# A change to a kernel

A Trainium2 kernel in Tile for eight cores. Each change is traced through the code before it is run; then its result is given, and at the end why.

## The inputs

From the reference program:

~~~python
kernel_name = 'mk_prb_d1_jaxref_r4_f24f47'
~~~

The reference program's inputs, by name, type and shape, before any split over the cores:

~~~text
L0_attn_x: bfloat16 [16, 1024, 256]
L0_attn_w_qkv: bfloat16 [768, 256]
L0_attn_b_qkv: bfloat16 [768]
L0_attn_w_out: bfloat16 [256, 256]
L0_attn_b_out: bfloat16 [256]
L0_ffn_base_w: bfloat16 [256, 256]
L0_ffn_base_b: bfloat16 [256]
L0_ffn_lora_A: bfloat16 [256, 8]
L0_ffn_lora_B: bfloat16 [8, 8, 256]
L0_ffn_router_w: bfloat16 [8, 256]
L0_ffn_router_b: bfloat16 [8]
~~~

## The kernel

This version passes the check below.

~~~python
from collections import deque
from contextlib import ExitStack
from itertools import islice
import ml_dtypes
import numpy as np
import concourse.bass as bass
from concourse import mybir
F32 = mybir.dt.float32
BF = mybir.dt.bfloat16
AF = mybir.ActivationFunctionType
ALU = mybir.AluOpType
AX = mybir.AxisListType
PSUM = bass.MemoryType.PSUM
T, D, H, DH = 1024, 256, 16, 16
NBLK = T // 128
RC_MAX = 1e25
RC_MIN = 1e-25
SWAP32 = [i ^ 1 for i in range(32)]
def input_shard_spec():
    return {"L0_attn_x": (("core_a", "core_b", "hbm"), None, None)}
def _rope_tables():
    inv = (1.0 / 10000.0 ** (np.arange(0, DH, 2, dtype=np.float32) / np.float32(DH))).astype(np.float32)
    ang = np.arange(T, dtype=np.float32)[None, :] * inv[:, None]
    cos, sin = np.cos(ang), np.sin(ang)
    ct = np.zeros((128, T), np.float32)
    st = np.zeros((128, T), np.float32)
    for p in range(128):
        i = (p % DH) // 2
        ct[p] = cos[i]
        st[p] = -sin[i] if p % 2 == 0 else sin[i]
    return ct.astype(ml_dtypes.bfloat16), st.astype(ml_dtypes.bfloat16)
def head_of(g, i):
    t, v = g // 2, g % 2
    return 8 * t + 2 * i + v
class K:
    pass
def kernel(tc, ins, outs):
    nc = tc.nc
    out = outs[0]
    x = ins["L0_attn_x"]
    ct_np, st_np = _rope_tables()
    ct_d = nc.inline_tensor(ct_np, name="rope_cos")
    st_d = nc.inline_tensor(st_np, name="rope_sin")
    id_d = nc.inline_tensor(np.eye(128, dtype=np.float32).astype(ml_dtypes.bfloat16), name="ident")
    msk = np.zeros((128, 2), np.float32)
    for p in range(128):
        msk[p, (p // DH) % 2] = 1.0
    mk_d = nc.inline_tensor(msk, name="headmask")
    ET = mybir.EngineType
    with (
        tc.tile_pool(name="const", bufs=1) as cp,
        ExitStack() as wstack,
        nc.allow_low_precision(reason="bf16 activations"),
        tc.manual_schedule(engines={ET.PE, ET.Activation, ET.DVE, ET.Pool, ET.SP}),
    ):
        wp = wstack.enter_context(tc.tile_pool(name="work", bufs=2))
        ppool = wstack.enter_context(tc.tile_pool(name="pp", bufs=7))
        psA = wstack.enter_context(tc.tile_pool(name="psA", bufs=1, space=PSUM))
        pstack = wstack.enter_context(ExitStack())
        ps = K()
        def open_psum(ns, nm):
            pstack.close()
            ps.S = pstack.enter_context(tc.tile_pool(name=f"psS{ns}", bufs=ns, space=PSUM, reuse_waits="tile"))
            ps.M = pstack.enter_context(tc.tile_pool(name=f"psM{nm}", bufs=nm, space=PSUM, reuse_waits="tile"))
        def mtile(shape, dt):
            return ps.M.tile(shape, dt, name="M")
        open_psum(2, 3)
        xs = cp.tile([128, 16, D], BF, name="xs")
        xv = x.rearrange("b (k p) f -> p (b k) f", p=128)
        wq_raw = cp.tile([128, 6, D], BF, name="wq_raw")
        wqv = ins["L0_attn_w_qkv"].rearrange("(t p) d -> p t d", p=128)
        ident = cp.tile([128, 128], BF, name="ident")
        ct = cp.tile([128, T], BF, name="ct")
        st = cp.tile([128, T], BF, name="st")
        hm = cp.tile([128, 2], F32, name="hm")
        bqk_b = cp.tile([128, 4], BF, name="bqk_b")
        bv = cp.tile([128, D], BF, name="bv")
        br = cp.tile([128, 8], BF, name="br")
        wo_raw = cp.tile([128, 2, D], BF, name="wo_raw")
        bw_raw = cp.tile([128, 2, D], BF, name="bw_raw")
        AR = cp.tile([128, 2, 16], BF, name="AR")
        rw_raw = cp.tile([8, D], BF, name="rw_raw")
        Bm_raw = cp.tile([64, D], BF, name="Bm_raw")
        bo2 = cp.tile([1, 2, D], BF, name="bo2")
        nc.gpsimd.memset(ident[:], 1.0)
        nc.gpsimd.affine_select(
            ident[:], ident[:], pattern=[[1, 128]], compare_op=ALU.is_equal, fill=0.0, base=0, channel_multiplier=-1
        )
        nc.sync.dma_start(out=xs[:, 0:2, :], in_=xv[:, 0:2, :])
        nc.scalar.dma_start(out=xs[:, 2:4, :], in_=xv[:, 2:4, :])
        nc.sync.dma_start(out=wq_raw[:, 0:4, :], in_=wqv[:, 0:4, :])
        nc.scalar.dma_start(out=wq_raw[:, 4:6, :], in_=wqv[:, 4:6, :])
        nc.sync.dma_start(out=ct[:], in_=ct_d[:, :])
        with nc.allow_non_contiguous_dma(reason="tiny bias"):
            nc.scalar.dma_start(
                out=bqk_b[:], in_=ins["L0_attn_b_qkv"][0:512].rearrange("(t p) -> p t", p=128)
            )
        nc.sync.dma_start(out=xs[:, 4:8, :], in_=xv[:, 4:8, :])
        nc.sync.dma_start(out=st[:], in_=st_d[:, :])
        nc.scalar.dma_start(out=hm[:], in_=mk_d[:, :])
        nc.sync.dma_start(out=bv[:], in_=ins["L0_attn_b_qkv"][512:768].partition_broadcast(128))
        for c in range(2, 4):
            nc.sync.dma_start(out=xs[:, 4 * c : 4 * c + 4, :], in_=xv[:, 4 * c : 4 * c + 4, :])
        nc.sync.dma_start(out=wo_raw[:], in_=ins["L0_attn_w_out"].rearrange("(t p) d -> p t d", p=128))
        nc.sync.dma_start(out=bw_raw[:], in_=ins["L0_ffn_base_w"].rearrange("(t p) d -> p t d", p=128))
        nc.sync.dma_start(out=rw_raw[:], in_=ins["L0_ffn_router_w"][:, :])
        nc.sync.dma_start(out=AR[:, :, 0:8], in_=ins["L0_ffn_lora_A"].rearrange("(k p) r -> p k r", p=128))
        nc.sync.dma_start(out=Bm_raw[:], in_=ins["L0_ffn_lora_B"].rearrange("e r d -> (e r) d"))
        nc.sync.dma_start(out=br[:], in_=ins["L0_ffn_router_b"][:].partition_broadcast(128))
        nc.sync.dma_start(out=bo2[:, 0, :], in_=ins["L0_attn_b_out"][:].unsqueeze(0))
        nc.sync.dma_start(out=bo2[:, 1, :], in_=ins["L0_ffn_base_b"][:].unsqueeze(0))
        eps = 1e-5
        half = cp.tile([128, 4], F32, name="half")
        nc.gpsimd.memset(half[:], -0.5)
        B = []
        xnTa = cp.tile([128, 2, 2, T], BF, name="xnT")
        KTa = cp.tile([128, 4, T], BF, name="KT")
        Qa = cp.tile([128, 8, T], BF, name="Q")
        Va = cp.tile([128, 16, H, 32], BF, name="V")
        zTa = cp.tile([65, 2, T], BF, name="zT")
        for b in range(2):
            k = K()
            k.xnT = xnTa[:, b, :, :]
            k.mv = cp.tile([128, 8, 2], F32, name=f"mv{b}")
            k.rstd = cp.tile([128, 8], F32, name=f"rstd{b}")
            k.KT = [KTa[:, 2 * b + t, :] for t in range(2)]
            k.Q = [[Qa[:, 4 * b + 2 * t + v, :] for v in range(2)] for t in range(2)]
            k.V = Va[:, 8 * b : 8 * b + 8, :, :]
            k.zT = zTa[:, b, :]
            B.append(k)
        On = [cp.tile([128, 16, 32], BF, name=f"On{i}") for i in range(2)]
        mine = cp.tile([128, 15, D], BF, name="mine")
        every = cp.tile([128, 8, 15, D], BF, name="every")
        mine2 = cp.tile([128, 258], BF, name="mine2")
        every2 = cp.tile([128, 8, 258], BF, name="every2")
        rcs = cp.tile([128, 256], F32, name="rcs")
        rcn = [0]
        nc.gpsimd.memset(mine2[:, 256:258], 0.0)
        ones = cp.tile([128, 128], BF, name="ones")
        nc.gpsimd.memset(ones[:], 1.0)
        ext = cp.tile([128, 4], F32, name="ext")
        flag = cp.tile([1, 1], mybir.dt.int32, name="flag")
        WT = cp.tile([128, 2, 768], BF, name="WT")
        WTs = cp.tile([128, 2, 512], BF, name="WTs")
        bqk = cp.tile([128, 4], F32, name="bqk")
        bqks = cp.tile([128, 4], F32, name="bqks")
        baseT = cp.tile([128, 2, D], BF, name="baseT")
        Wo = cp.tile([128, 4, D], BF, name="Wo")
        Bm = cp.tile([65, D], BF, name="Bm")
        wpad = (
            wq_raw[:, 0:4, :]
            .rearrange("p a b -> p (a b)")
            .rearrange("p (n g i d) -> p n g i d", n=2, g=4, i=4)
        )
        def ln_stats(b, js):
            k = B[b]
            for j in js:
                stt = wp.tile([128, 6], F32, name="bn")
                nc.vector.bn_stats(stt[:], xs[:, 8 * b + j, :])
                nc.vector.bn_aggr(k.mv[:, j, :], stt[:])
        def ln_rstd(b, j0, n):
            k = B[b]
            vs = wp.tile([128, 4], F32, name="vs")
            nc.vector.tensor_scalar(vs[:, 0:n], k.mv[:, j0 : j0 + n, 1], eps, None, ALU.add)
            nc.gpsimd.tensor_tensor(k.rstd[:, j0 : j0 + n], vs[:, 0:n], half[:, 0:n], ALU.pow)
        def ln_apply(b, j, o):
            k = B[b]
            nc.vector.tensor_scalar(
                o, xs[:, 8 * b + j, :], k.mv[:, j, 0:1], k.rstd[:, j : j + 1], ALU.subtract, ALU.mult
            )
        XN = {}
        def ln_dve(b, j0, n):
            XN[b, j0] = xn = wp.tile([128, 4, D], BF, name="xn")
            for j in range(n):
                ln_stats(b, range(j0 + j, j0 + j + 1))
                if j == n - 1:
                    ln_rstd(b, j0, n)
                yield "d", 410
            yield "d", 410
            for j in range(0, n, 2):
                for jj in (j, j + 1):
                    ln_apply(b, j0 + jj, xn[:, jj, :])
                yield "d", 512
        def ln_late(b, j0):
            yield "d", 0
            for j in (0, 2):
                for jj in (j, j + 1):
                    ln_apply(b, j0 + jj, XN[b, j0][:, jj, :])
                yield "d", 512
        def ln_seg(b, j0, n):
            k = B[b]
            drive(dq, [("lnd", b, j0)])
            xn = XN[b, j0]
            pt = mtile([128, 2, 512], BF)
            for j in range(n):
                for kt in range(2):
                    nc.tensor.transpose(
                        pt[:, kt, 128 * j : 128 * j + 128], xn[:, j, 128 * kt : 128 * kt + 128], ident[:]
                    )
            nc.vector.tensor_copy(k.xnT[:, :, 128 * j0 : 128 * (j0 + n)], pt[:, :, 0 : 128 * n])
            yield "p", 280 * n
        def qk_mm(b, j0, n, t, isk, swapped, p):
            k = B[b]
            col = 128 * t + (256 if isk else 0)
            w = WTs if swapped else WT
            for kt in range(2):
                nc.tensor.matmul(
                    p,
                    lhsT=w[:, kt, col : col + 128],
                    rhs=k.xnT[:, kt, 128 * j0 : 128 * (j0 + n)],
                    start=kt == 0,
                    stop=kt == 1,
                )
        def qk_seg(b, j0, n, t, isk):
            k = B[b]
            bi = (2 if isk else 0) + t
            sl = slice(128 * j0, 128 * (j0 + n))
            w = 128 * n
            p1 = mtile([128, 512], F32)
            qk_mm(b, j0, n, t, isk, False, p1[:, 0:w])
            t1 = wp.tile([128, 512], BF, name="t1")
            nc.vector.scalar_tensor_tensor(
                t1[:, 0:w], p1[:, 0:w], bqk[:, bi : bi + 1], ct[:, sl], ALU.add, ALU.mult
            )
            yield "p", 170 * n
            p2 = mtile([128, 512], F32)
            qk_mm(b, j0, n, t, isk, True, p2[:, 0:w])
            t2 = wp.tile([128, 512], BF, name="t2")
            nc.vector.scalar_tensor_tensor(
                t2[:, 0:w], p2[:, 0:w], bqks[:, bi : bi + 1], st[:, sl], ALU.add, ALU.mult
            )
            if isk:
                nc.vector.tensor_tensor(k.KT[t][:, sl], t1[:, 0:w], t2[:, 0:w], ALU.add)
            else:
                nc.vector.tensor_tensor(t1[:, 0:w], t1[:, 0:w], t2[:, 0:w], ALU.add)
                for v in range(2):
                    nc.vector.tensor_scalar(k.Q[t][v][:, sl], t1[:, 0:w], hm[:, v : v + 1], None, ALU.mult)
            yield "p", 250 * n
        def v_early(b, j0):
            k = B[b]
            pt = mtile([128, 2, D], F32)
            for jj in range(2):
                j = j0 + jj
                for kt in range(2):
                    nc.tensor.matmul(
                        pt[:, jj, :],
                        lhsT=k.xnT[:, kt, 128 * j : 128 * j + 128],
                        rhs=WT[:, kt, 512:768],
                        start=kt == 0,
                        stop=False,
                    )
                nc.tensor.matmul(pt[:, jj, :], lhsT=ones[0:1, :], rhs=bv[0:1, :], start=False, stop=True)
            nc.scalar.copy(k.V[:, j0 : j0 + 2, :, 0:16], pt[:].rearrange("p j (h d) -> p j h d", h=H))
            yield "p", 600
        def v_pair(b, j0):
            k = B[b]
            pt = mtile([128, 2, D], F32)
            for jj in range(2):
                j = j0 + jj
                for kt in range(2):
                    nc.tensor.matmul(
                        pt[:, jj, :],
                        lhsT=k.xnT[:, kt, 128 * j : 128 * j + 128],
                        rhs=WT[:, kt, 512:768],
                        start=kt == 0,
                        stop=kt == 1,
                    )
            nc.vector.tensor_tensor(
                k.V[:, j0 : j0 + 2, :, 0:16],
                pt[:].rearrange("p j (h d) -> p j h d", h=H),
                bv[:].rearrange("p (h d) -> p h d", h=H).unsqueeze(1).broadcast_to([128, 2, H, DH]),
                ALU.add,
            )
            yield "p", 600
        def prep_pad():
            nc.gpsimd.memset(wpad, 0.0)
            for g in range(4):
                t, v = g // 2, g % 2
                src = wo_raw[:].rearrange("p n (t i v d) -> p n t i v d", t=2, i=4, v=2)[:, :, t, :, v, :]
                nc.gpsimd.tensor_copy(wpad[:, :, g, :, 0:16], src)
        def prep_base():
            nc.vector.tensor_scalar(Bm[0:64, :], Bm_raw[:], 2.0, None, ALU.mult)
            nc.vector.tensor_tensor(Bm[64:65, :], bo2[:, 0, :], bo2[:, 1, :], ALU.add)
            bps = mtile([128, 2, 512], BF)
            for kt in range(2):
                for n in range(2):
                    nc.tensor.transpose(
                        bps[:, kt, 128 * n : 128 * n + 128], bw_raw[:, n, 128 * kt : 128 * kt + 128], ident[:]
                    )
                nc.tensor.transpose(
                    bps[:, kt, 256:264], rw_raw[:, 128 * kt : 128 * kt + 128], ident[0:8, 0:8]
                )
            nc.vector.tensor_copy(baseT[:], bps[:, :, 0:256])
            nc.vector.tensor_copy(AR[:, :, 8:16], bps[:, :, 256:264])
            yield "p", 400
        def prep_wo():
            ops = mtile([128, 4, D], BF)
            for g in range(4):
                for n in range(2):
                    nc.tensor.transpose(
                        ops[:, g, 128 * n : 128 * n + 128],
                        wpad[:, n, g, :, :].rearrange("p i d -> p (i d)"),
                        ident[:],
                    )
            nc.vector.tensor_copy(Wo[:], ops[:])
            yield "p", 1100
        def ffn(b):
            k = B[b]
            pt = mtile([128, 8, 16], F32)
            for j in range(8):
                for kt in range(2):
                    nc.tensor.matmul(
                        pt[:, j, :],
                        lhsT=k.xnT[:, kt, 128 * j : 128 * j + 128],
                        rhs=AR[:, kt, :],
                        start=kt == 0,
                        stop=kt == 1,
                    )
            lg = wp.tile([128, 8, 8], F32, name="lg")
            mid = wp.tile([128, 8, 8], F32, name="mid")
            nc.vector.tensor_tensor(
                lg[:], pt[:, :, 8:16], br[:].unsqueeze(1).broadcast_to([128, 8, 8]), ALU.add
            )
            nc.vector.tensor_copy(mid[:], pt[:, :, 0:8])
            mx = wp.tile([128, 8], F32, name="mx")
            nc.vector.tensor_reduce(mx[:], lg[:], AX.X, ALU.max)
            nc.vector.tensor_tensor(lg[:], lg[:], mx[:].unsqueeze(2).broadcast_to([128, 8, 8]), ALU.subtract)
            yield "p", 500
            ge = wp.tile([128, 8, 8], F32, name="ge")
            nc.scalar.activation(ge[:], lg[:], AF.Exp)
            yield "d", 0
            sm = wp.tile([128, 8], F32, name="sm")
            nc.vector.tensor_reduce(sm[:], ge[:], AX.X, ALU.add)
            nc.vector.reciprocal(sm[:], sm[:])
            gb = wp.tile([128, 8, 8], BF, name="gb")
            nc.gpsimd.tensor_tensor(gb[:], ge[:], sm[:].unsqueeze(2).broadcast_to([128, 8, 8]), ALU.mult)
            z = wp.tile([128, 8, 64], BF, name="z")
            nc.gpsimd.tensor_tensor(
                z[:].rearrange("p j (e r) -> p j e r", e=8),
                gb[:].unsqueeze(3).broadcast_to([128, 8, 8, 8]),
                mid[:].unsqueeze(2).broadcast_to([128, 8, 8, 8]),
                ALU.mult,
            )
            yield "d", 0
            zp = mtile([64, 1024], BF)
            for j in range(8):
                nc.tensor.transpose(zp[:, 128 * j : 128 * j + 128], z[:, j, :], ident[:])
            nc.vector.tensor_copy(k.zT[0:64, :], zp[:])
            yield "p", 1100
        def oproj_mm(b, OT, j, pt, g0, g1):
            k = B[b]
            tk = slice(128 * j, 128 * j + 128)
            off = 128 * (j % 4)
            if g0 == 0:
                for kt in range(2):
                    nc.tensor.matmul(pt, lhsT=k.xnT[:, kt, tk], rhs=baseT[:, kt, :], start=kt == 0, stop=False)
                nc.tensor.matmul(pt, lhsT=k.zT[:, tk], rhs=Bm[:], start=False, stop=False)
            for g in range(g0, g1):
                nc.tensor.matmul(pt, lhsT=OT[g][:, off : off + 128], rhs=Wo[:, g, :], start=False, stop=g == 3)
        def oproj_out(b, j, pt):
            jj = 8 * b + j
            dst = mine[:, jj, :] if jj < 15 else mine2[:, 0:D]
            nc.vector.tensor_tensor(dst, pt, xs[:, jj, :], ALU.add)
        def oproj(b, OT, j, split=False):
            if any(o is OT for _, o in late):
                run_late()
            pt = mtile([128, D], F32)[:]
            oproj_mm(b, OT, j, pt, 0, 1)
            if split:
                yield "p", 640
            oproj_mm(b, OT, j, pt, 1, 4)
            oproj_out(b, j, pt)
            yield "p", 640
        ov = out.rearrange("(r b) (k p) f -> p r (b k) f", b=2, p=128)
        def send(cc, si, lo, n):
            inc = cc.remote_dma_broadcast_einops(
                every[:, :, lo : lo + n, :],
                mine[:, lo : lo + n, :],
                remote_sem=cc.sems[si],
                repeat="R p b f -> S p R b f",
            )
            cc.wait_inc(cc.sems[si], inc, acquire=[every[:, :, lo : lo + n, :]])
        def store(lo, n, engs):
            if n == 1:
                for r in (0, 4):
                    nc.sync.dma_start(out=ov[:, r : r + 4, lo, :], in_=every[:, r : r + 4, lo, :])
                return
            for r in range(8):
                engs[r % len(engs)].dma_start(out=ov[:, r, lo : lo + n, :], in_=every[:, r, lo : lo + n, :])
        HALVES = (slice(0, 64), slice(64, 128))
        def store_last(h):
            nc.sync.dma_start(out=ov[h, :, 15, :], in_=every2[h, :, 0:D])
        misc = deque()
        dq = deque()
        late = deque()
        def run_late():
            while late:
                late.popleft()[0]()
        def add(key, gen, q=None):
            (misc if q is None else q).append([key, gen])
        def step(q):
            try:
                return next(q[0][1])
            except StopIteration:
                q.popleft()
                return None
        def pump(np_):
            while misc and np_ > 0:
                r = step(misc)
                if r is None or r[0] == "d":
                    continue
                np_ -= 1
        def pump_d():
            while dq:
                if step(dq) is not None:
                    break
        def drive(q, keys):
            while any(m[0] in keys for m in q):
                step(q)
        def need(keys):
            drive(misc, keys)
        def drain(gen):
            for _ in gen:
                pass
        def slack(n):
            for _ in range(n):
                yield "w", 0
        SEGS = [[(0, 4), (4, 4)], [(0, 4), (4, 4)]]
        def add_seg(b, j0, n, what):
            for it in what:
                if it == "ln":
                    add(("ln", b, j0), ln_seg(b, j0, n))
                elif it[0] == "v":
                    for jj in range(0, n, 2):
                        add(("v", b, j0 + jj), v_pair(b, j0 + jj))
                else:
                    t = int(it[1])
                    add((it[0], b, j0, t), qk_seg(b, j0, n, t, it[0] == "k"))
        def keys_s(b, q0, w, t):
            r = []
            for j0, n in SEGS[b]:
                if 128 * j0 < q0 + w:
                    r.append(("k", b, j0, t))
                    if 128 * (j0 + n) > q0:
                        r.append(("q", b, j0, t))
            return r
        def keys_v(b, jmax):
            return [("v", b, j) for j in (0, 2, 4, 6) if j <= jmax]
        def units(q0, w, last=False):
            pcs = []
            for j in range((q0 + w) // 128):
                qs = max(q0, 128 * j)
                pcs.append((j, qs - q0, q0 + w - qs))
            res = []
            rest = pcs[::-1] if w == 128 else pcs[:]
            while rest:
                first = rest.pop(0)
                cur, tot = [first], first[2]
                while rest and tot + rest[0][2] <= 512 and not (last and len(rest) == 1):
                    tot += rest[0][2]
                    cur.append(rest.pop(0))
                co, lst = 0, []
                for (j, qo, ww) in cur:
                    lst.append((j, qo, co, ww))
                    co += ww
                res.append(lst)
            return res
        pend = deque()
        def flush_pv(n):
            while len(pend) > n:
                pend.popleft()()
        def normalize(acc, q0, w, OT, g):
            nb = w // 32
            t1 = wp.tile([128, 16, 32], F32, name="nt")
            nc.vector.transpose(t1[:, 0:nb, :].rearrange("p a b -> p (a b)"), acc[:, 0:w])
            rc = rcs[:, rcn[0] : rcn[0] + nb]
            rcn[0] += nb
            nc.vector.reciprocal(rc, t1[:, 0:nb, 16])
            o = On[g % 2]
            eng = nc.vector if q0 == 896 else nc.gpsimd
            eng.tensor_tensor(
                o[:, 0:nb, 0:16],
                t1[:, 0:nb, 0:16],
                rc.unsqueeze(2).broadcast_to([128, nb, 16]),
                ALU.mult,
            )
            if g not in OT:
                need(OT.get("after", ()))
                OT[g] = wp.tile([128, 512], BF, name=f"OT{g}")
            lo = q0 % 512
            def fin():
                nc.vector.transpose(OT[g][:, lo : lo + w], o[:, 0:nb, :].rearrange("p a b -> p (a b)"))
            run_late()
            if q0 == 896:
                fin()
            else:
                late.append((fin, OT))
        def group(b, q0, w, g, rate, OT):
            k = B[b]
            t, v = g // 2, g % 2
            need(keys_s(b, q0, w, t))
            spec = units(q0, w, q0 == 896 and g == 3)
            accbox = []
            nun = len(spec)
            for ui, pieces in enumerate(spec):
                W = sum(p[3] for p in pieces)
                Ps = []
                for pr in range(2):
                    heads = (2 * pr, 2 * pr + 1)
                    s = ps.S.tile([128, 2, 512], F32, name="S")
                    for (j, qo, co, ww) in pieces:
                        for hi, i in enumerate(heads):
                            nc.tensor.matmul(
                                s[:, hi, co : co + ww],
                                lhsT=k.KT[t][32 * i : 32 * i + 32, 128 * j : 128 * j + 128],
                                rhs=k.Q[t][v][32 * i : 32 * i + 32, q0 + qo : q0 + qo + ww],
                                start=True,
                                stop=True,
                                tile_position=(32 * i, 0),
                            )
                    P = ppool.tile([128, 2, 512], BF, name="P")
                    nc.scalar.activation(P[:, :, 0:W], s[:, :, 0:W], AF.Exp, scale=0.25)
                    for (j, qo, co, ww) in pieces:
                        if 128 * j >= q0:
                            nc.gpsimd.affine_select(
                                P[:, :, co : co + 128],
                                P[:, :, co : co + 128],
                                pattern=[[0, 2], [1, 128]],
                                compare_op=ALU.is_ge,
                                fill=0.0,
                                base=0,
                                channel_multiplier=-1,
                            )
                    Ps.append(P)
                def pv(ui=ui, pieces=pieces, Ps=Ps):
                    if ui == 0:
                        accbox.append(psA.tile([128, 512], F32, name="A"))
                    acc = accbox[0]
                    for pi, (j, qo, co, ww) in enumerate(pieces):
                        for i in range(4):
                            h = head_of(g, i)
                            nc.tensor.matmul(
                                acc[32 * i : 32 * i + 32, qo : qo + ww],
                                lhsT=k.V[:, j, h, :],
                                rhs=Ps[i // 2][:, i % 2, co : co + ww],
                                start=ui == 0 and pi == 0,
                                stop=ui == nun - 1 and pi == len(pieces) - 1,
                                tile_position=(0, 32 * i),
                                skip_group_check=True,
                            )
                    if ui == nun - 1:
                        normalize(acc, q0, w, OT, g)
                pv.norm = ui == nun - 1
                pv.v = keys_v(b, max(p[0] for p in pieces))
                pend.append(pv)
                if len(pend) > 2:
                    need(pend[0].v)
                    if pend[0].norm:
                        run_late()
                        flush_pv(2)
                        pump(rate.pop(0) if rate else 1)
                    else:
                        pump(rate.pop(0) if rate else 1)
                        run_late()
                        flush_pv(2)
                        pump_d()
                else:
                    for _ in range(4):
                        nc.tensor.matmul(warmA[:, 0:128], lhsT=ident[:], rhs=ident[:], start=True, stop=True)
                    pump(rate.pop(0) if rate else 1)
                    pump_d()
        def exact(fb, fps):
            flat = {
                "x": xnTa[:].rearrange("p b k t -> p (b k t)"),
                "k": KTa[:].rearrange("p n t -> p (n t)"),
                "q": Qa[:].rearrange("p n t -> p (n t)"),
                "v": Va[:].rearrange("p j h d -> p (j h d)"),
                "z": zTa[:].rearrange("p b t -> p (b t)"),
                "xs": xs[:].rearrange("p j f -> p (j f)"),
            }
            NM = 1920
            mk = fb.tile([128, NM], BF, name="mk")
            nc.gpsimd.memset(mk[:], 0.0)
            nc.gpsimd.affine_select(
                mk[:], mk[:], pattern=[[-1, NM]], compare_op=ALU.is_ge, fill=-1e30, base=896, channel_multiplier=1
            )
            O = fb.tile([128, 512], BF, name="fO")
            nc.gpsimd.memset(O[:], 0.0)
            res = fb.tile([128, 16 * D], BF, name="fres")
            with tc.For_i(0, 2, 1) as b, tc.For_i(0, 8, 1) as qb:
                with tc.For_i(0, 2, 1) as t:
                    kc = fb.tile([128, 1024], BF, name="fk")
                    nc.gpsimd.tensor_copy(kc[:], flat["k"][:, bass.ds(b * 2048 + t * 1024, 1024)])
                    with tc.For_i(0, 2, 1) as v:
                        qc = fb.tile([128, 128], BF, name="fq")
                        nc.gpsimd.tensor_copy(
                            qc[:], flat["q"][:, bass.ds(b * 4096 + t * 2048 + qb * 128 + v * 1024, 128)]
                        )
                        for i in range(4):
                            rows = slice(32 * i, 32 * i + 32)
                            sp = fps.tile([128, 1024], F32, name="fS")
                            for c0 in (0, 512):
                                nc.tensor.matmul(
                                    sp[:, c0 : c0 + 512],
                                    lhsT=qc[rows, :],
                                    rhs=kc[rows, c0 : c0 + 512],
                                    start=True,
                                    stop=True,
                                    tile_position=(32 * i, 0),
                                )
                            sb = fb.tile([128, 1024], F32, name="fs")
                            nc.vector.tensor_tensor(sb[:], sp[:], mk[:, bass.ds(qb * -128 + 896, 1024)], ALU.add)
                            nm = fb.tile([128, 1], F32, name="fm")
                            nc.vector.tensor_reduce(nm[:], sb[:], AX.X, ALU.max)
                            nc.vector.tensor_scalar(nm[:], nm[:], -0.25, None, ALU.mult)
                            P = fb.tile([128, 1024], BF, name="fP")
                            nc.scalar.activation(P[:], sb[:], AF.Exp, bias=nm[:], scale=0.25)
                            tp = fps.tile([128, 1024], BF, name="fT")
                            for j in range(8):
                                c = slice(128 * j, 128 * j + 128)
                                nc.tensor.transpose(tp[:, c], P[:, c], ident[:])
                            PT = fb.tile([128, 1024], BF, name="fPT")
                            nc.vector.tensor_copy(PT[:], tp[:])
                            op = fps.tile([128, 32], F32, name="fA")
                            for j in range(8):
                                nc.tensor.matmul(
                                    op[:],
                                    lhsT=PT[:, 128 * j : 128 * j + 128],
                                    rhs=flat["v"][:, bass.ds(b * 4096 + t * 256 + v * 32 + (512 * j + 64 * i), 32)],
                                    start=j == 0,
                                    stop=j == 7,
                                )
                            rc = fb.tile([128, 1], F32, name="fr")
                            nc.vector.reciprocal(rc[:], op[:, 16:17])
                            nc.vector.tensor_scalar(
                                O[:, bass.ds(t * 256 + v * 128 + 32 * i, 16)], op[:, 0:16], rc[:, 0:1], None, ALU.mult
                            )
                tp = fps.tile([128, 1024], BF, name="fT")
                for g in range(4):
                    c = slice(128 * g, 128 * g + 128)
                    nc.tensor.transpose(tp[:, c], O[:, c], ident[:])
                OTf = fb.tile([128, 512], BF, name="fOT")
                nc.vector.tensor_copy(OTf[:], tp[:, 0:512])
                rp = fps.tile([128, D], F32, name="fR")
                for kt in range(2):
                    nc.tensor.matmul(
                        rp[:],
                        lhsT=flat["x"][:, bass.ds(b * 2048 + qb * 128 + kt * 1024, 128)],
                        rhs=baseT[:, kt, :],
                        start=kt == 0,
                        stop=False,
                    )
                nc.tensor.matmul(
                    rp[:], lhsT=flat["z"][:, bass.ds(b * 1024 + qb * 128, 128)], rhs=Bm[:], start=False, stop=False
                )
                for g in range(4):
                    nc.tensor.matmul(
                        rp[:], lhsT=OTf[:, 128 * g : 128 * g + 128], rhs=Wo[:, g, :], start=False, stop=g == 3
                    )
                nc.vector.tensor_tensor(
                    res[:, bass.ds(b * 2048 + qb * 256, D)],
                    rp[:],
                    flat["xs"][:, bass.ds(b * 2048 + qb * 256, D)],
                    ALU.add,
                )
            nc.vector.tensor_copy(mine[:].rearrange("p j f -> p (j f)"), res[:, 0 : 15 * D])
            nc.vector.tensor_copy(mine2[:, 0:D], res[:, 15 * D :])
        k0 = B[0]
        xn0 = wp.tile([128, 4, D], BF, name="xn")
        ln_stats(0, range(2))
        ln_rstd(0, 0, 2)
        nc.gpsimd.tensor_copy(bqk[:], bqk_b[:])
        ln_stats(0, range(2, 4))
        ln_rstd(0, 2, 2)
        for j in range(4):
            ln_apply(0, j, xn0[:, j, :])
        nc.vector.stream_shuffle(bqks[:], bqk[:], SWAP32)
        nc.gpsimd.memset(k0.V[:, 0:4, :, 16:32], 1.0)
        for o in On:
            nc.gpsimd.memset(o[:], 0.0)
        nc.gpsimd.memset(k0.V[:, 4:8, :, 16:32], 1.0)
        nc.gpsimd.memset(B[1].V[:, :, :, 16:32], 1.0)
        for b in range(2):
            nc.gpsimd.memset(B[b].zT[64:65, :], 1.0)
        warm = mtile([128, 512], F32)
        def warmup(n):
            for _ in range(n):
                nc.tensor.matmul(warm[:, 0:128], lhsT=ident[:], rhs=ident[:], start=True, stop=True)
        wps = ps.S.tile([128, 2, 1024], BF, name="S")
        def wt_transpose(ts):
            for t in ts:
                for kt in range(2):
                    nc.tensor.transpose(
                        wps[:, kt, 128 * t : 128 * t + 128], wq_raw[:, t, 128 * kt : 128 * kt + 128], ident[:]
                    )
        def wt_evac(t):
            def two(ap):
                return ap[:, :, 0:512].rearrange("p k (s c) -> p k s c", s=2)[:, :, :, 128 * t : 128 * t + 128]
            nc.scalar.copy(two(WT), two(wps))
            sv = two(wps).rearrange("p k s (a two) -> p k s a two", two=2)
            dv = two(WTs).rearrange("p k s (a two) -> p k s a two", two=2)
            for kt in range(2):
                nc.scalar.copy(dv[:, kt, :, :, 0], sv[:, kt, :, :, 1])
                nc.scalar.copy(dv[:, kt, :, :, 1], sv[:, kt, :, :, 0])
        warmup(30)
        wt_transpose((0, 2, 1, 3))
        wt_evac(0)
        warmup(12)
        xp = [mtile([128, 2, 512], BF) for _ in range(2)]
        for hf in range(2):
            for j in range(2):
                for kt in range(2):
                    nc.tensor.transpose(
                        xp[hf][:, kt, 128 * j : 128 * j + 128],
                        xn0[:, 2 * hf + j, 128 * kt : 128 * kt + 128],
                        ident[:],
                    )
        for hf in range(2):
            nc.vector.tensor_copy(k0.xnT[:, :, 256 * hf : 256 * hf + 256], xp[hf][:, :, 0:256])
        ln_stats(0, [4, 5])
        wt_evac(1)
        warmup(3)
        wt_transpose((4, 5))
        nc.scalar.copy(WT[:, :, 512:768], wps[:, :, 512:768])
        s2 = ps.S.tile([128, 2, 512], F32, name="S")
        pq = [psA.tile([128, 512], F32, name="A")[:], mtile([128, 512], F32)[:]]
        pk = [mtile([128, 512], F32)[:], s2[:, 0, :]]
        for isk, (p1, p2) in ((False, pq), (True, pk)):
            qk_mm(0, 0, 4, 0, isk, False, p1)
            qk_mm(0, 0, 4, 0, isk, True, p2)
        t1q, t1k = (wp.tile([128, 512], BF, name="t1") for _ in range(2))
        t2q, t2k = (wp.tile([128, 512], BF, name="t2") for _ in range(2))
        ka, kb = slice(0, 128), slice(128, 512)
        nc.scalar.activation(t2q[:], pq[1], AF.Identity, bias=bqks[:, 0:1])
        for c in (ka, kb):
            nc.scalar.activation(t1k[:, c], pk[0][:, c], AF.Identity, bias=bqk[:, 2:3])
            nc.scalar.activation(t2k[:, c], pk[1][:, c], AF.Identity, bias=bqks[:, 2:3])
        nc.vector.scalar_tensor_tensor(t1q[:], pq[0], bqk[:, 0:1], ct[:, 0:512], ALU.add, ALU.mult)
        nc.vector.tensor_tensor(t2q[:], t2q[:], st[:, 0:512], ALU.mult)
        nc.vector.tensor_tensor(t1q[:], t1q[:], t2q[:], ALU.add)
        nc.vector.tensor_tensor(t1k[:, ka], t1k[:, ka], ct[:, ka], ALU.mult)
        nc.vector.tensor_tensor(t2k[:, ka], t2k[:, ka], st[:, ka], ALU.mult)
        nc.vector.tensor_scalar(k0.Q[0][0][:, 0:512], t1q[:], hm[:, 0:1], None, ALU.mult)
        nc.vector.tensor_tensor(k0.KT[0][:, ka], t1k[:, ka], t2k[:, ka], ALU.add)
        nc.vector.tensor_tensor(t1k[:, kb], t1k[:, kb], ct[:, kb], ALU.mult)
        nc.vector.tensor_tensor(t2k[:, kb], t2k[:, kb], st[:, kb], ALU.mult)
        nc.vector.tensor_tensor(k0.KT[0][:, kb], t1k[:, kb], t2k[:, kb], ALU.add)
        nc.vector.tensor_scalar(k0.Q[0][1][:, 0:512], t1q[:], hm[:, 1:2], None, ALU.mult)
        drain(v_early(0, 0))
        ln_stats(0, [6, 7])
        ln_rstd(0, 4, 4)
        XN[0, 4] = wp.tile([128, 4, D], BF, name="xn")
        open_psum(3, 1)
        warmA = psA.tile([128, 512], F32, name="A")
        with tc.collective(replica_groups=[list(range(8))], shared_outs=[every[:], every2[:]], sems=7) as cc:
            def run_chunk(b, q0, w, OT, rate, hook=None):
                for g in range(4):
                    group(b, q0, w, g, rate, OT)
                    if hook is not None:
                        hook(g)
            def send_item(key, si, lo, n, nw=2):
                def gen():
                    for _ in range(nw):
                        yield "w", 0
                    send(cc, si, lo, n)
                    store(lo, n, [nc.sync])
                    yield "d", 0
                add(key, gen())
            OTs = [{} for _ in range(4)]
            OTs[2]["after"] = [("o", 0, j) for j in range(4)]
            OTs[3]["after"] = [("o", 0, j) for j in range(4, 8)]
            add(("v", 0, 2), v_pair(0, 2))
            add_seg(0, 0, 4, ["k1", "q1"])
            add_seg(0, 4, 4, ["ln", "k0", "q0"])
            def hook0(g):
                if g == 1:
                    prep_pad()
            add(("lnd", 0, 4), ln_late(0, 4), dq)
            run_chunk(0, 0, 512, OTs[0], [], hook=hook0)
            add(("lnd", 1, 0), ln_dve(1, 0, 4), dq)
            add(("lnd", 1, 4), ln_dve(1, 4, 4), dq)
            def part(key, gen, n=1):
                add(key, islice(gen, n))
            f0 = ffn(0)
            add_seg(0, 4, 4, ["v"])
            add("prep", prep_base())
            add_seg(0, 4, 4, ["k1", "q1"])
            part(("ffn", 0), f0)
            add("prep", prep_wo())
            part(("ffn", 0), f0)
            add_seg(1, 0, 4, ["ln"])
            part(("ffn", 0), f0)
            add_seg(1, 0, 4, ["k0"])
            part(("ffn", 0), f0)
            for j in range(4):
                add(("o", 0, j), oproj(0, OTs[0], j))
            send_item(("s", 0), 0, 0, 4, 0)
            add_seg(1, 0, 4, ["q0", "v", "k1", "q1"])
            add_seg(1, 4, 4, ["ln"])
            run_chunk(0, 512, 512, OTs[1], [])
            f1 = ffn(1)
            def hook1(g):
                if g == 0:
                    for j in range(4, 8):
                        add(("o", 0, j), oproj(0, OTs[1], j))
                    send_item(("s", 1), 1, 4, 4, 0)
                    part(("ffn", 1), f1)
                    add_seg(1, 4, 2, ["v"])
                    part(("ffn", 1), f1)
                    add_seg(1, 6, 2, ["v"])
                    part(("ffn", 1), f1)
                    add_seg(1, 4, 4, ["k1", "q1"])
                    part(("ffn", 1), f1)
            add_seg(1, 4, 4, ["k0", "q0"])
            run_chunk(1, 0, 512, OTs[2], [], hook=hook1)
            def hook2(g):
                if g == 0:
                    for j in range(4):
                        add(("o", 1, j), oproj(1, OTs[2], j))
                    send_item(("s", 2), 2, 8, 4, 0)
            run_chunk(1, 512, 256, OTs[3], [], hook=hook2)
            def hook3(g):
                if g == 0:
                    add("w", slack(1))
                    for j in (4, 5):
                        add(("o", 1, j), oproj(1, OTs[3], j, True))
                    send_item(("s", 3), 3, 12, 2)
            run_chunk(1, 768, 128, OTs[3], [], hook=hook3)
            def hook4(g):
                if g == 0:
                    add("w", slack(1))
                    add(("o", 1, 6), oproj(1, OTs[3], 6, True))
                    send_item(("s", 4), 4, 14, 1)
            run_chunk(1, 896, 128, OTs[3], [], hook=hook4)
            need([m[0] for m in misc])
            NR = 252
            nc.vector.tensor_reduce(ext[:, 0:1], rcs[:, 0:NR], AX.X, ALU.max)
            nc.vector.tensor_reduce(ext[:, 1:2], rcs[:, 0:NR], AX.X, ALU.min)
            flush_pv(0)
            pt7 = mtile([128, D], F32)[:]
            oproj_mm(1, OTs[3], 7, pt7, 0, 4)
            nc.vector.tensor_reduce(ext[:, 2:3], rcs[:, NR:256], AX.X, ALU.max)
            nc.vector.tensor_reduce(ext[:, 3:4], rcs[:, NR:256], AX.X, ALU.min)
            nc.vector.tensor_tensor(ext[:, 0:1], ext[:, 0:1], ext[:, 2:3], ALU.max)
            nc.vector.tensor_tensor(ext[:, 1:2], ext[:, 1:2], ext[:, 3:4], ALU.min)
            nc.vector.tensor_scalar(ext[:, 2:3], ext[:, 0:1], RC_MAX, None, ALU.is_gt)
            nc.vector.scalar_tensor_tensor(mine2[:, 256:257], ext[:, 1:2], RC_MIN, ext[:, 2:3], ALU.is_lt, ALU.max)
            oproj_out(1, 7, pt7)
            incs = [
                cc.remote_dma_broadcast_einops(
                    every2[h, :, :], mine2[h, :], remote_sem=cc.sems[5 + i], repeat="R p f -> S p R f"
                )
                for i, h in enumerate(HALVES)
            ]
            for i, h in enumerate(HALVES):
                cc.wait_inc(cc.sems[5 + i], incs[i], acquire=[every2[h, :, :]])
                store_last(h)
        nc.vector.tensor_reduce(ext[:, 3:4], every2[:, :, 256], AX.X, ALU.max)
        fb16 = wp.tile([128, 1], BF, name="fb16")
        nc.vector.tensor_copy(fb16[:], ext[:, 3:4])
        fp = mtile([128, 512], F32)
        nc.tensor.matmul(fp[0:1, 0:1], lhsT=fb16[:], rhs=ones[:, 0:1], start=True, stop=True)
        nc.vector.tensor_copy(flag[:], fp[0:1, 0:1])
        wstack.close()
        unsafe = nc.values_load(flag[0:1, 0:1], min_val=0, max_val=128)
        with ExitStack() as fstack:
            fb = fstack.enter_context(tc.tile_pool(name="fb", bufs=2))
            fps = fstack.enter_context(tc.tile_pool(name="fps", bufs=1, space=PSUM))
            with tc.If(unsafe > 0):
                exact(fb, fps)
                with tc.collective(
                    replica_groups=[list(range(8))], shared_outs=[every[:], every2[:]], sems=2
                ) as cc:
                    inc = cc.remote_dma_broadcast_einops(
                        every[:], mine[:], remote_sem=cc.sems[0], repeat="R p b f -> S p R b f"
                    )
                    cc.wait_inc(cc.sems[0], inc, acquire=[every[:]])
                    inc = cc.remote_dma_broadcast_einops(
                        every2[:], mine2[:], remote_sem=cc.sems[1], repeat="R p f -> S p R f"
                    )
                    cc.wait_inc(cc.sems[1], inc, acquire=[every2[:]])
                store(0, 15, [nc.sync])
                for h in HALVES:
                    store_last(h)
~~~

## The check

Each version is built for the chip and then run in the instruction-level simulator with its race detector on. The run must end, and the outputs must be finite and agree with the reference within bounds. A version can fail by a data race, a semaphore race, a deadlock, NaN or inf, wrong values, a read of memory that it has not written, or a refusal by the build. The simulator fills memory that was never written with NaN and refuses most reads of bytes that still belong to an earlier tile. Tile gives a tile its slot at its first write; tiles of one tag take their slots in the order in which the code first writes them, while other ready work may be reordered; a deadlock over slots is found when the kernel is built.

## Change 1, to the kernel above

~~~diff
--- before.py
+++ after.py
@@ -191,13 +191,14 @@
             k = B[b]
             drive(dq, [("lnd", b, j0)])
             xn = XN[b, j0]
-            pt = mtile([128, 2, 512], BF)
-            for j in range(n):
-                for kt in range(2):
-                    nc.tensor.transpose(
-                        pt[:, kt, 128 * j : 128 * j + 128], xn[:, j, 128 * kt : 128 * kt + 128], ident[:]
-                    )
-            nc.vector.tensor_copy(k.xnT[:, :, 128 * j0 : 128 * (j0 + n)], pt[:, :, 0 : 128 * n])
+            for h in range(0, n, 2):
+                pt = mtile([128, 2, 256], BF)
+                for j in range(2):
+                    for kt in range(2):
+                        nc.tensor.transpose(
+                            pt[:, kt, 128 * j : 128 * j + 128], xn[:, h + j, 128 * kt : 128 * kt + 128], ident[:]
+                        )
+                nc.vector.tensor_copy(k.xnT[:, :, 128 * (j0 + h) : 128 * (j0 + h + 2)], pt[:])
             yield "p", 280 * n
         def qk_mm(b, j0, n, t, isk, swapped, p):
             k = B[b]
@@ -216,19 +217,22 @@
             bi = (2 if isk else 0) + t
             sl = slice(128 * j0, 128 * (j0 + n))
             w = 128 * n
-            p1 = mtile([128, 512], F32)
-            qk_mm(b, j0, n, t, isk, False, p1[:, 0:w])
             t1 = wp.tile([128, 512], BF, name="t1")
-            nc.vector.scalar_tensor_tensor(
-                t1[:, 0:w], p1[:, 0:w], bqk[:, bi : bi + 1], ct[:, sl], ALU.add, ALU.mult
-            )
-            yield "p", 170 * n
-            p2 = mtile([128, 512], F32)
-            qk_mm(b, j0, n, t, isk, True, p2[:, 0:w])
             t2 = wp.tile([128, 512], BF, name="t2")
-            nc.vector.scalar_tensor_tensor(
-                t2[:, 0:w], p2[:, 0:w], bqks[:, bi : bi + 1], st[:, sl], ALU.add, ALU.mult
-            )
+            for sw, (tt, bias, tab) in enumerate(((t1, bqk, ct), (t2, bqks, st))):
+                for h in range(0, n, 2):
+                    pt = mtile([128, 256], F32)
+                    qk_mm(b, j0 + h, 2, t, isk, sw == 1, pt[:])
+                    nc.vector.scalar_tensor_tensor(
+                        tt[:, 128 * h : 128 * h + 256],
+                        pt[:],
+                        bias[:, bi : bi + 1],
+                        tab[:, 128 * (j0 + h) : 128 * (j0 + h + 2)],
+                        ALU.add,
+                        ALU.mult,
+                    )
+                if sw == 0:
+                    yield "p", 170 * n
             if isk:
                 nc.vector.tensor_tensor(k.KT[t][:, sl], t1[:, 0:w], t2[:, 0:w], ALU.add)
             else:
@@ -254,23 +258,22 @@
             yield "p", 600
         def v_pair(b, j0):
             k = B[b]
-            pt = mtile([128, 2, D], F32)
-            for jj in range(2):
-                j = j0 + jj
+            for j in (j0, j0 + 1):
+                pt = mtile([128, D], F32)
                 for kt in range(2):
                     nc.tensor.matmul(
-                        pt[:, jj, :],
+                        pt[:],
                         lhsT=k.xnT[:, kt, 128 * j : 128 * j + 128],
                         rhs=WT[:, kt, 512:768],
                         start=kt == 0,
                         stop=kt == 1,
                     )
-            nc.vector.tensor_tensor(
-                k.V[:, j0 : j0 + 2, :, 0:16],
-                pt[:].rearrange("p j (h d) -> p j h d", h=H),
-                bv[:].rearrange("p (h d) -> p h d", h=H).unsqueeze(1).broadcast_to([128, 2, H, DH]),
-                ALU.add,
-            )
+                nc.vector.tensor_tensor(
+                    k.V[:, j, :, 0:16],
+                    pt[:].rearrange("p (h d) -> p h d", h=H),
+                    bv[:].rearrange("p (h d) -> p h d", h=H),
+                    ALU.add,
+                )
             yield "p", 600
         def prep_pad():
             nc.gpsimd.memset(wpad, 0.0)
@@ -281,28 +284,27 @@
         def prep_base():
             nc.vector.tensor_scalar(Bm[0:64, :], Bm_raw[:], 2.0, None, ALU.mult)
             nc.vector.tensor_tensor(Bm[64:65, :], bo2[:, 0, :], bo2[:, 1, :], ALU.add)
-            bps = mtile([128, 2, 512], BF)
             for kt in range(2):
+                bps = mtile([128, 512], BF)
                 for n in range(2):
                     nc.tensor.transpose(
-                        bps[:, kt, 128 * n : 128 * n + 128], bw_raw[:, n, 128 * kt : 128 * kt + 128], ident[:]
-                    )
-                nc.tensor.transpose(
-                    bps[:, kt, 256:264], rw_raw[:, 128 * kt : 128 * kt + 128], ident[0:8, 0:8]
-                )
-            nc.vector.tensor_copy(baseT[:], bps[:, :, 0:256])
-            nc.vector.tensor_copy(AR[:, :, 8:16], bps[:, :, 256:264])
+                        bps[:, 128 * n : 128 * n + 128], bw_raw[:, n, 128 * kt : 128 * kt + 128], ident[:]
+                    )
+                nc.tensor.transpose(bps[:, 256:264], rw_raw[:, 128 * kt : 128 * kt + 128], ident[0:8, 0:8])
+                nc.vector.tensor_copy(baseT[:, kt, :], bps[:, 0:256])
+                nc.vector.tensor_copy(AR[:, kt, 8:16], bps[:, 256:264])
             yield "p", 400
         def prep_wo():
-            ops = mtile([128, 4, D], BF)
-            for g in range(4):
-                for n in range(2):
-                    nc.tensor.transpose(
-                        ops[:, g, 128 * n : 128 * n + 128],
-                        wpad[:, n, g, :, :].rearrange("p i d -> p (i d)"),
-                        ident[:],
-                    )
-            nc.vector.tensor_copy(Wo[:], ops[:])
+            for h in range(2):
+                ops = mtile([128, 2, D], BF)
+                for g in range(2):
+                    for n in range(2):
+                        nc.tensor.transpose(
+                            ops[:, g, 128 * n : 128 * n + 128],
+                            wpad[:, n, 2 * h + g, :, :].rearrange("p i d -> p (i d)"),
+                            ident[:],
+                        )
+                nc.vector.tensor_copy(Wo[:, 2 * h : 2 * h + 2, :], ops[:])
             yield "p", 1100
         def ffn(b):
             k = B[b]
@@ -342,10 +344,11 @@
                 ALU.mult,
             )
             yield "d", 0
-            zp = mtile([64, 1024], BF)
-            for j in range(8):
-                nc.tensor.transpose(zp[:, 128 * j : 128 * j + 128], z[:, j, :], ident[:])
-            nc.vector.tensor_copy(k.zT[0:64, :], zp[:])
+            for h in range(2):
+                zp = mtile([64, 512], BF)
+                for j in range(4):
+                    nc.tensor.transpose(zp[:, 128 * j : 128 * j + 128], z[:, 4 * h + j, :], ident[:])
+                nc.vector.tensor_copy(k.zT[0:64, 512 * h : 512 * h + 512], zp[:])
             yield "p", 1100
         def oproj_mm(b, OT, j, pt, g0, g1):
             k = B[b]
@@ -750,7 +753,7 @@
         ln_stats(0, [6, 7])
         ln_rstd(0, 4, 4)
         XN[0, 4] = wp.tile([128, 4, D], BF, name="xn")
-        open_psum(3, 1)
+        open_psum(3, 2)
         warmA = psA.tile([128, 512], F32, name="A")
         with tc.collective(replica_groups=[list(range(8))], shared_outs=[every[:], every2[:]], sems=7) as cc:
             def run_chunk(b, q0, w, OT, rate, hook=None):
@@ -858,7 +861,7 @@
         nc.vector.tensor_reduce(ext[:, 3:4], every2[:, :, 256], AX.X, ALU.max)
         fb16 = wp.tile([128, 1], BF, name="fb16")
         nc.vector.tensor_copy(fb16[:], ext[:, 3:4])
-        fp = mtile([128, 512], F32)
+        fp = mtile([128, 256], F32)
         nc.tensor.matmul(fp[0:1, 0:1], lhsT=fb16[:], rhs=ones[:, 0:1], start=True, stop=True)
         nc.vector.tensor_copy(flag[:], fp[0:1, 0:1])
         wstack.close()
~~~

### Trace

1. Hunks in diff order.
 - `ln_seg`: one M tile `[128, 2, 512]` BF becomes two `[128, 2, 256]` BF tiles, each with its own copy into `k.xnT`.
 - `qk_seg`: two `[128, 512]` F32 tiles become four `[128, 256]` F32 tiles. `t1` and `t2` are both requested first.
 - `v_pair`: one `[128, 2, D]` F32 tile becomes two `[128, D]` tiles with one add each.
 - `prep_base`: one `[128, 2, 512]` BF tile becomes a `[128, 512]` BF tile per `kt`.
 - `prep_wo`: one `[128, 4, D]` BF tile becomes two `[128, 2, D]` tiles.
 - `ffn`: `zp` `[64, 1024]` BF becomes two `[64, 512]` tiles.
 - `open_psum(3, 1)` becomes `open_psum(3, 2)`: tag M gets two slots in pool psM2.
 - `fp` becomes `[128, 256]` F32.

2. `ln_seg` by hand, with n = 4. For h = 0, j = 0, 1 reads `xn[:, 0]` and `xn[:, 1]`, fills `pt[:, kt, 0:256]`, and copies to columns `128*j0 .. 128*(j0+2)`. For h = 2 it reads `xn[:, 2]` and `xn[:, 3]` and copies to `128*(j0+2) .. 128*(j0+4)`. Together these are the old 512 columns. Both sides of the copy are [128, 2, 256]. Each transpose writes 128 contiguous bf16, an even run on a word boundary, so every element lands at its own address. The value check closes.

3. `qk_seg`, n = 4. For sw = 0, h = 0, `qk_mm(b, j0, 2, ...)` takes `rhs` columns `128*j0 .. 128*(j0+2)`, 256 wide, into `pt[:]` of 256 F32. The result goes to `t1[:, 0:256]` with `ct` at the same 256 columns. h = 2 gives `t1[:, 256:512]` with `ct` from `128*(j0+2)`. sw = 1 does the same with WTs, `bqks`, `st` into `t2`. Are `t1` and `t2` whole before `t1[:, 0:w] + t2[:, 0:w]`? Both halves are written for w = 512, so yes. The single yield after sw = 0 keeps two "p" steps. Each op has one PSUM tensor input (`pt`) and one SBUF table, which is within the limit of one PSUM tensor input per VectorE instruction.

4. `v_pair`: j = j0, then j0+1, with two matmuls into `pt[:]` per j. The add takes `pt` as (h d), `bv` as (h d), and out `k.V[:, j, :, 0:16]`, all [128, 16, 16]. Keys and coverage are unchanged.

5. `prep_base`: kt = 0 writes bps columns 0:256 and 256:264; both are then copied to `baseT[:, 0, :]` and `AR[:, 0, 8:16]`. kt = 1 does the other half. The unwritten columns 264:512 are never read. Transposing `rw_raw` `[8, 128]` gives [128, 8], which fits. `prep_wo`: h = 0 covers g 0, 1 and h = 1 covers `2*h+g` = 2, 3, into `Wo[:, 0:2]` and `Wo[:, 2:4]`. `zp`: h = 0 uses z of j 0..3 into zT columns 0:512, and h = 1 uses 4..7 into 512:1024. The data is right in all three.

6. Could the slots deadlock? Each of these tiles is filled and evacuated before the next M tile is first written, except in `oproj(..., split=True)`, whose `pt` is held across a yield. `misc` steps only its head generator, so no other M tile is opened in between. Two slots cannot be harder to obtain than the former one slot, provided they exist.

7. That leaves their space. PSUM has 8 banks of 2 KiB per partition, 16 KiB in all, as the Trainium skill's PSUM page states. Pools open after `open_psum(3, 2)`:
 - psA: bufs=1, tag A `[128, 512]` F32 = 2048 B, one bank.
 - psS3: bufs=3, tag S `[128, 2, 512]` F32 = 4096 B, two banks each, 12288 B, six banks.
 - psM2: bufs=2, tag M.
 `pstack.close()` releases only the former psS2 and psM3. psA is entered in `wstack`, so its bank stays. Seven banks are held, and one bank of 2048 B is left for psM2.

8. How large is an M slot? Tiles of the tag in psM2: `ln_seg` 2·256·2 = 1024 B; `qk_seg` 1024 B; `v_pair` 1024 B; `bps` 1024 B; `ops` 2·256·2 = 1024 B; `ffn` `pt` 8·16·4 = 512 B; `zp` 1024 B; `oproj` and `pt7` 1024 B; `fp` 1024 B. `v_early`, at 2048 B, runs before the reopening. So the maximum is 1024 B, and two raw tiles would be 2048 B, exactly the one bank left. The halving evidently aims at this.

9. Does a slot cost only 1024 B? In Tile, a PSUM tile is padded to one bank, and two live tiles never share a bank. Each M slot therefore takes 2048 B, and psM2 takes 4096 B. Total: 2048 + 12288 + 4096 = 18432 B against 16384 B, that is 9 banks against 8. The passing counts fit the same rule: 1 + 2·2 + 3 = 8 for `open_psum(2, 3)`, and 1 + 3·2 + 1 = 8 for `open_psum(3, 1)`, both at the brim.

10. Could the new pool borrow a bank by lifetime? The group loop uses S, A and M together: `pv` writes acc, S tiles are pending under exp, and `pump` fills M tiles. All three pools are open at once until `wstack.close()`, so no bank is free to lend. The later `fps` pool opens only after that close: fS 2 + fT 1 + fA 1 + fR 1 = 5 banks, and it is untouched.

11. If slots were packed two to a bank after all, a `start=True` in one half would clear the bits of the other half. Groups in M complete one after another on TensorE, and finished data survives a clearing of bits, so values would hold. But a matmul into one half beside a VectorE read of the other would be same-bank traffic needing an order. That branch matters only if the allocator does not pad.

12. Weighing: the value rewrites in steps 2 to 5 all close. The one fault is the ninth bank at `open_psum(3, 2)`, met at build before any instruction is simulated and independent of schedule. What is left open is whether padding really applies to sub-bank tiles of this pool; the stated rule says it does. The forecast is a refusal for lack of PSUM space.

Verdict before the run: the build refuses it (chance of passing: 13 in 100).

### Result

The version was refused by the build.

~~~text
ValueError: Not enough space for pool "psM2" with 4 kb per partition, max_allocated=0 in MemoryType.PSUM. There was 1 banks left
Pool allocated at kernel.py:80
~~~

## Trying a fix

Step 9 found it: the message's 4 kb is psM2's two padded slots, and its 1 bank is what psA and psS3 leave. Dropping one S slot frees two banks and keeps both M slots; the name carries both counts so that psS2 is not reused.

~~~diff
--- before.py
+++ after.py
@@ -61,5 +61,5 @@
         def open_psum(ns, nm):
             pstack.close()
-            ps.S = pstack.enter_context(tc.tile_pool(name=f"psS{ns}", bufs=ns, space=PSUM, reuse_waits="tile"))
+            ps.S = pstack.enter_context(tc.tile_pool(name=f"psS{ns}_{nm}", bufs=ns, space=PSUM, reuse_waits="tile"))
             ps.M = pstack.enter_context(tc.tile_pool(name=f"psM{nm}", bufs=nm, space=PSUM, reuse_waits="tile"))
         def mtile(shape, dt):
@@ -754,5 +754,5 @@
         ln_rstd(0, 4, 4)
         XN[0, 4] = wp.tile([128, 4, D], BF, name="xn")
-        open_psum(3, 2)
+        open_psum(2, 2)
         warmA = psA.tile([128, 512], F32, name="A")
         with tc.collective(replica_groups=[list(range(8))], shared_outs=[every[:], every2[:]], sems=7) as cc:
~~~

The pools now take 1 + 2·2 + 2 = 7 of 8 banks. With two S slots, each S tile waits for the exp of the tile two earlier, which stands before it in the code, so no slot cycle arises. Halved M tiles are evacuated before reuse. The remaining risk is a fault in the rewritten segments that the refusal hid, or in the changed bank placement; both look small. Chance of passing: 90 in 100.

The patched version passed the check.

The run confirms that two M slots fit once one S slot is given up, and that the halved M tiles pass (the patched version was not run on a chip). The patch cures the fault by giving up a slot elsewhere: S goes from three slots to two, so an S tile now waits for the exp of the tile two earlier instead of three earlier. By the same count `open_psum(3, 1)` would also fit, with 8 of 8 banks, but it gives up the second M slot. The rename was not tested alone, so its need is unproven.

## Why change 1 failed

The deciding rule is Tile's allocation rule: each slot of a PSUM pool is rounded up to a whole bank, so halving a tile's bytes below one bank frees no space. Before the change, `open_psum(3, 1)` asked for a single M slot, which took the last bank exactly, and the first phase's `open_psum(2, 3)` paid for its M slots with fewer S slots.

On a chip. The build refuses this version, so no program exists and nothing reaches a chip.

The trace in hindsight. Steps 7 to 9 decided it, and they hold. The message settles the doubt left in step 12: padding does apply to these sub-bank tiles. It also makes the branch of step 11, two tiles packed into one bank, void for separate pool tiles. The value checks of steps 2 to 5 and the slot argument of step 6 were not run in the refused version; the patched version keeps those hunks and both M slots, and passed the check.

To carry over. When a change shrinks PSUM tiles to afford a larger `bufs`, count each slot as a whole number of 2 KiB banks, at least one, and add the banks of every pool open at that point. Where too few banks are free, a further slot in one pool can be paid for with banks that another open pool gives up.
